# A change to a kernel

A Trainium2 kernel in raw Bass. Each change is traced through the code before it is run; then its result is given, and at the end why.

## The inputs

From the reference program:

~~~python
kernel_name = 'mk_hybrid_d1_jaxref_r8_f18a81'
~~~

The reference program's inputs, by name, type and shape:

~~~text
L0_attn_a_hidden_states: float32 [1, 2048, 256]
L0_attn_a_Wq_idx: float32 [256, 256]
L0_attn_a_bq_idx: float32 [256]
L0_attn_a_Wk_idx: float32 [256, 256]
L0_attn_a_bk_idx: float32 [256]
L0_attn_a_idx_w: float32 [4]
L0_attn_a_w_ctrl: float32 [256]
L0_attn_a_b_ctrl: float32 []
L0_attn_a_Wq: float32 [256, 3072]
L0_attn_a_W_dkv: float32 [256, 128]
L0_attn_a_kv_norm_w: float32 [64]
L0_attn_a_W_ukv: float32 [64, 4096]
L0_attn_a_Wo: float32 [2048, 256]
L0_attn_b_w_dkv: float32 [128, 256]
L0_attn_b_w_q: float32 [256, 256]
L0_attn_b_w_uk: float32 [256, 128]
L0_attn_b_w_uv: float32 [256, 128]
L0_attn_b_w_o: float32 [256, 256]
L0_ffn_gate_w: float32 [256, 8]
L0_ffn_w1: float32 [8, 256, 224]
L0_ffn_w2: float32 [8, 224, 256]
L0_ffn_w3: float32 [8, 256, 224]
L0_ffn_sw1: float32 [256, 224]
L0_ffn_sw2: float32 [224, 256]
L0_ffn_sw3: float32 [256, 224]
L0_ffn_expert_bias: float32 [8]
~~~

## The kernel

This version passes the check below. Parts that the changes do not touch are left out, as marked.

~~~python
from contextlib import ExitStack
import concourse.bass as bass
from concourse import mybir
F32 = mybir.dt.float32
F32R = mybir.dt.float32r
BF16 = mybir.dt.bfloat16
U32 = mybir.dt.uint32
I32 = mybir.dt.int32
ALU = mybir.AluOpType
ACT = mybir.ActivationFunctionType
AX = mybir.AxisListType
P = 128
S = 2048
D = 256
NT = S // P
KC = D // P
CH = 512
NCH = S // CH
LN_EPS = 1e-5
NEG = -1.0e9
HA, DN, DR, DV, RANK = 16, 128, 64, 128, 64
HALF = DR // 2
# ... lines 23 to 29 stand in the diff
SLOPE = 0.0625
KVB = 128
SCALE_B = float(DHB) ** -0.5
R_LO, R_HI2, R_ALIBI, R_MAX = 16, 32, 48, 49
HIDE = -1.0e30
E, HID, TOPK = 8, 224, 2
EE = E + 1
HH = HID // 2
SLOTS = TOPK * S // P + E
GT = 8
TOP = 8
# ... lines 41 to 48 left out
class Chain:
    def __init__(self, eng, sem):
        self.eng, self.sem, self.n = eng, sem, 0
    def step(self, ins):
        ins.then_inc(self.sem, 1)
        self.n += 1
    def wait(self, back=0):
        self.eng.wait_ge(self.sem, self.n - back if back else self.n)
class Phase(ExitStack):
# ... lines 58 to 60 left out
    def sb(self, name, shape, dt=F32):
        return self.enter_context(self.nc.sbuf_tensor(f"{self.tag}_{name}", shape, dt))
    def sem(self, name):
        self.used.append(self.enter_context(self.nc.semaphore(f"{self.tag}_{name}")))
# ... lines 65 to 73 left out
def layernorm(nc, tag, x, xT, bank, ident, mean, rstd):
    DEEP = 4
    with Phase(nc, tag) as phase:
        sb, sem = phase.sb, phase.sem
# ... lines 78 to 89 left out
        with nc.Block() as block:
            @block.vector
            def _(dve):
# ... lines 93 to 110 left out
                chain.step(nc.vector.reciprocal(rstd[:], std[:]))
# ... lines 112 to 119 left out
            def _(act):
                act.wait_ge(var_ready, 1)
                nc.scalar.activation(std[:], var[:], ACT.Sqrt).then_inc(std_ready, 1)
                act.sem_inc(stored, DEEP)
# ... lines 124 to 131 left out
            def _(pe):
                pe.sem_inc(turned, DEEP)
# ... lines 134 to 142 left out
def index_mask(nc, arg, x, xT, psum, bank, const, bias, empty, filled, sent, bias_at, q_rows):
    with Phase(nc, "ix") as phase:
        sb, sem = phase.sb, phase.sem
# ... lines 146 to 158 left out
        with Phase(nc, "ixp") as inner:
# ... lines 160 to 181 left out
            with nc.Block() as block:
# ... lines 183 to 206 left out
                def _(pe):
                    pe.wait_ge(loaded, LOADS * 16)
                    for n in range(HI * NCH):
                        h, c = divmod(n, NCH)
# ... lines 211 to 222 left out
                def _(act):
                    act.wait_ge(loaded, LOADS * 16)
                    for n in range(HI * NCH):
                        h, c = divmod(n, NCH)
# ... lines 227 to 232 left out
                def _(dve):
# ... lines 234 to 239 left out
                    for n in range(HI * NCH):
                        h, c = divmod(n, NCH)
# ... lines 242 to 252 left out
                    chain.step(nc.vector.reciprocal(ez[:], ez[:]))
# ... lines 254 to 280 left out
        for g in range(NT // GT):
# ... lines 282 to 287 left out
            index_threshold(nc, f"ixt{g}", g, arg, xT, bank, const, scores, kth, masked, junk_act, row, flag, aim, shift,
                            places, best, pick, bad_row, unsolved, top, bias, empty, filled, free, q_rows)
def index_scores(nc, tag, g, xT, psum, w_q, b_q, q_stack, k_stack, k_lo, q_alone, relu, weight, scores, high, low):
# ... lines 291 to 294 left out
    def pair(h):
        return psum[:, h * WIDE:(h + 1) * WIDE]
    with Phase(nc, tag) as phase:
# ... lines 298 to 306 left out
        with nc.Block() as block:
# ... lines 308 to 325 left out
            def _(pe):
                for n in range(HI * QC):
                    c, h = divmod(n, HI)
                    for k in range(KC):
                        last = nc.tensor.matmul(pair(h)[:, c * CH:(c + 1) * CH], w_q[:, k, h, :, :].rearrange("p a d -> p (a d)"),
# ... lines 331 to 334 left out
                for u in range(UNITS):
                    t, half = divmod(u, HALVES)
                    if half == 0:
                        pe.wait_ge(staged, 2 * (t + 1))
                    for h in range(HI):
# ... lines 340 to 343 left out
                        for part, (queries, keys) in enumerate(((q_stack[:, h, t * P:(t + 1) * P], k_stack[:, h, :]),
                                                                (q_alone[t % 2][:, h, :], k_lo[:, h // 2, :]))):
                            for c in range(2):
                                cols = slice(half * WIDE + c * CH, half * WIDE + (c + 1) * CH)
                                last = nc.tensor.matmul(pair(h)[:, c * CH:(c + 1) * CH], queries, keys[:, cols],
# ... lines 349 to 351 left out
            def _(act):
                for n in range(HI * QC):
                    c, h = divmod(n, HI)
                    act.wait_ge(projected, n + 1)
                    nc.scalar.activation(q_stack[:, h, c * CH:(c + 1) * CH], pair(h)[:, c * CH:(c + 1) * CH], ACT.Identity,
                                         bias=b_q[:, h:h + 1]).then_inc(high_done, 1)
                for u in range(UNITS):
                    for h in range(HI):
# ... lines 360 to 362 left out
                        nc.scalar.activation(relu[:, h, :], pair(h), ACT.Relu).then_inc(relu_done, 1)
            @block.vector
            def _(dve):
                for n in range(HI * QC):
                    c, h = divmod(n, HI)
                    rows, cols = low(h), slice(c * CH, (c + 1) * CH)
                    dve.wait_ge(high_done, n + 1)
                    nc.vector.scalar_tensor_tensor(out=q_stack[rows, h, cols], in0=pair(h)[rows, c * CH:(c + 1) * CH],
                                                   scalar=b_q[rows, h:h + 1], in1=q_stack[rows, h, cols].bitcast(F32),
                                                   op0=ALU.add, op1=ALU.subtract).then_inc(low_done, 1)
                for u in range(UNITS):
                    t, half = divmod(u, HALVES)
# ... lines 375 to 383 left out
def index_threshold(nc, tag, g, arg, xT, bank, const, scores, kth, masked, junk_act, row, flag, aim, shift, places, best,
                    pick, bad_row, unsolved, top, bias, empty, filled, free, q_rows):
# ... lines 386 to 388 left out
    DEEP = 4
# ... lines 390 to 402 left out
    with Phase(nc, tag) as phase:
# ... lines 404 to 421 left out
        with nc.Block() as block:
# ... lines 423 to 439 left out
            def _(pool):
                pool.wait_ge(heads_in, 6 * 16)
                for n in range(QT):
# ... lines 443 to 449 left out
                    for m, (r, table) in enumerate(((r1, cos), (r2, sin), (r2, cos), (r1, sin))):
# ... lines 451 to 455 left out
            def _(act):
# ... lines 457 to 477 left out
                for j in range(GT):
                    if j:
                        act.wait_ge(zero_step, 2 * j)
                    nc.scalar.activation(junk_act, scores[:, j, :], ACT.Sign,
                                         accum_out=row["signs"][:, j:j + 1]).then_inc(zero_step, 1)
                    act.wait_ge(zero_step, 2 * j + 1)
                    nc.scalar.activation(junk_act, junk_act, ACT.Abs,
                                         accum_out=row["nonzero"][:, j:j + 1]).then_inc(zero_step, 1)
                act.wait_ge(zero_step, 2 * GT)
                heads_store()
                for r in range(PROBES):
                    act.wait_ge(mid_ready, r + 1)
                    for j in range(GT // 2, GT):
                        if j > GT // 2:
                            act.wait_ge(sign_done, r * (GT // 2) + j - GT // 2)
                        nc.scalar.activation(junk_act, scores[:, j, :], ACT.Sign, bias=row["neg_mid"][:, j:j + 1],
                                             accum_out=row["signs"][:, j:j + 1]).then_inc(sign_done, 1)
# ... lines 495 to 499 left out
            def _(pe):
                pe.wait_ge(heads_in, 6 * 16)
                for n in range(HG * KC):
                    h, c = divmod(n, KC)
# ... lines 504 to 508 left out
                for n in range(QT + BEHIND):
                    if n < QT:
                        i, t = divmod(n, NT)
# ... lines 512 to 529 left out
            def _(dve):
# ... lines 531 to 534 left out
                def choose(into, where, value):
                    dve.sem_inc(go, 1)
                    step(nc.vector.copy_predicated(at[into], at[where], at[value]))
                def probe(first):
                    wait()
                    step(scalar(at["part"], at["at_lo"], aim[:, 0:1], None, ALU.subtract))
                    step(tensor(at["step"], at["at_lo"], at["at_hi"], ALU.subtract))
                    wait()
                    step(nc.vector.reciprocal(at["step"], at["step"]))
# ... lines 544 to 552 left out
                    step(tensor(at["step"], at["hi"], at["lo"], ALU.subtract))
                    wait()
                    step(tensor(at["step"], at["step"], at["part"], ALU.mult))
# ... lines 556 to 569 left out
                step(tensor(at["step"], at["high"], at["low"], ALU.subtract))
# ... lines 571 to 598 left out
                before = chain.n
                with dve.Fori(0, PROBES) as r:
                    chain.n = r * PROBE_STEPS + before
                    dve.wait_ge(mid_ready, r + 1)
                    for j in range(GT // 2):
                        chain.wait(back=1 if j else 0)
                        step(scalar(junk[j % 2], scores[:, j, :], row["mid"][:, j:j + 1], 0.0, ALU.is_ge, ALU.add,
                                    accum_out=row["count"][:, j:j + 1]))
# ... lines 607 to 617 left out
                chain.n = before + PROBES * PROBE_STEPS
                wait()
                for j in range(GT):
                    if j < GT // 2:
                        step(scalar(junk[j % 2], scores[:, j, :], row["hi"][:, j:j + 1], None, ALU.is_ge))
                    else:
                        step(scalar(junk[j % 2], scores[:, j, :], row["hi"][:, j:j + 1], 0.0, ALU.is_ge, ALU.add,
                                    accum_out=row["at_hi"][:, j:j + 1]))
# ... lines 626 to 651 left out
                with dve.If(some > 0):
# ... lines 653 to 656 left out
                    with dve.Fori(0, HALVINGS) as r:
# ... lines 658 to 662 left out
                        for j in range(GT):
                            halve.wait()
                            halve.step(scalar(junk[0], scores[:, j, :], row["mid"][:, j:j + 1], 0.0, ALU.is_ge, ALU.add,
                                              accum_out=row["count"][:, j:j + 1]))
# ... lines 667 to 670 left out
                        for into, where in (("lo", "enough"), ("hi", "short")):
                            dve.sem_inc(go, 1)
# ... lines 673 to 693 left out
                step(scalar(filled[:, rows], top[:, rows], 0.5 * NEG, None, ALU.is_ge))
def prepare_a(nc, arg, x, xT, bank, const, k_hi, k_lo, c_stack, w_out, nowhere):
    with Phase(nc, "pa") as phase:
        sb, sem = phase.sb, phase.sem
# ... lines 698 to 728 left out
        with nc.Block() as block:
# ... lines 730 to 795 left out
            def _(dve):
# ... lines 797 to 813 left out
                chain.step(nc.vector.reciprocal(rms[:], rms[:]))
# ... lines 815 to 823 left out
                    nc.vector.tensor_tensor(k_lo[:, part], bank[n][:], k_hi[:, part].bitcast(F32),
                                            ALU.subtract).then_inc(lo_done, 1)
                dve.wait_ge(c_done, 1)
                nc.vector.tensor_tensor(c_stack[:, :, RANK:], keys[:, :, 0:RANK], c_stack[:, :, 0:RANK].bitcast(F32),
                                        ALU.subtract).then_inc(lo_done, 1)
def attention_a(nc, arg, x, xT, bank, const, k_hi, k_lo, c_stack, bias, empty, filled, w_out, nowhere, q_rows):
    NG = HA // GH
    chunks = [(t + 4) // 4 for t in range(NT)]
    QB = [GH * sum(chunks[:t]) for t in range(NT + 1)]
    TB = [t * (t + 1) // 2 for t in range(NT + 1)]
# ... lines 834 to 839 stand in the diff
        q_hi = [sb(f"q_hi{p}", [P, GH * P], F32R) for p in range(2)]
        q_lo = [sb(f"q_lo{p}", [P, GH * P], F32R) for p in range(2)]
        prob = [[sb(f"prob0{h}", [P, S - P])[:] for h in range(GH)],
                [xT[:, h, :] for h in range(KC)] + [sb(f"prob1{h}", [P, S])[:] for h in range(KC, GH)]]
        pt_hi = [sb(f"pt_hi{n}", [P, GH * P], F32R) for n in range(RING)]
        pt_lo = [sb(f"pt_lo{n}", [P, GH * P], F32R) for n in range(RING)]
# ... lines 846 to 853 stand in the diff
        scores_ready = sem("scores_ready")
        scores_out = sem("scores_out")
        take_go = sem("take_go")
        max_ready = sem("max_ready")
        exp_done = sem("exp_done")
        turned = sem("turned")
        pt_hi_done = sem("pt_hi_done")
        pt_lo_done = sem("pt_lo_done")
        pv_done = sem("pv_done")
        kept = sem("kept")
        total_turned = sem("total_turned")
        inv_done = sem("inv_done")
        y_ready = sem("y_ready")
        x_added = sem("x_added")
# ... lines 868 to 901 stand in the diff
                def load(i, t):
                    g = i * NT + t
                    sp.wait_ge(q_lo_done, g + 1)
                    at = slice(g, g + 1) if isinstance(g, int) else bass.ds(g, 1)
                    sp.dma_start(q_row[t % DEEP][:], q_rows[at].rearrange("a p n -> p (a n)")).then_inc(q_in[t % DEEP], 16)
                with sp.Fori(0, NG) as i:
                    for t in range(NT):
                        load(i, t)
            @block.gpsimd
            def _(pool):
                def split_queries(i, t):
                    pool.wait_ge(q_hi_done, i * NT + t + 1)
                    nc.gpsimd.tensor_tensor(q_lo[t % 2][:], q_row[t % DEEP][:], q_hi[t % 2][:].bitcast(F32),
                                            ALU.subtract).then_inc(q_lo_done, 1)
                pool.sem_inc(q_lo_done, DEEP)
                with pool.Fori(0, NG) as i:
                    for t in range(NT):
                        split_queries(i, t)
            @block.tensor
            def _(pe):
                def score(i, t, h, c):
                    g, n = i * NT + t, i * QN + QB[t] + h * chunks[t] + c
                    w = min(CH, (t + 1) * P - c * CH)
                    if h == 0 and c == 0:
                        pe.wait_ge(q_lo_done, g + 1 + DEEP)
                    pe.wait_ge(scores_out, n + 1)
                    out = score_bank[(QB[t] + h * chunks[t] + c) % 2]
                    cols, head = slice(c * CH, c * CH + w), slice(h * P, (h + 1) * P)
                    nc.tensor.matmul(out[:, 0:w], q_hi[t % 2][:, head], k_hi[:, cols], start=True, stop=False)
                    nc.tensor.matmul(out[:, 0:w], q_hi[t % 2][:, head], k_lo[:, cols], start=False, stop=False)
                    nc.tensor.matmul(out[:, 0:w], q_lo[t % 2][:, head], k_hi[:, cols], start=False,
                                     stop=True).then_inc(scores_ready, 1)
                def turn(i, t, j):
                    g, n = i * NT + t, i * TN + TB[t] + j
                    if j == 0:
                        pe.wait_ge(exp_done, g * GH + GH)
                    pe.wait_ge(pt_lo_done, n + 1)
                    for h in range(GH):
                        last = nc.tensor.transpose(turn_bank[(TB[t] + j) % RING][:, h * P:(h + 1) * P],
                                                   prob[t % 2][h][:, j * P:(j + 1) * P], const["ident"][:])
                    last.then_inc(turned, 1)
                def weigh(i, t, j):
                    g, n = i * NT + t, i * TN + TB[t] + j
                    out, ring = out_bank, (TB[t] + j) % RING
                    pe.wait_ge(pt_lo_done, n + 1 + RING)
                    if j == 0:
                        pe.wait_ge(kept, g + 1)
                    nc.tensor.matmul(out[:], c_stack[:, j, :], pt_hi[ring][:], start=j == 0, stop=j == t,
                                     skip_group_check=True)
                    nc.tensor.matmul(out[0:RANK, :], c_stack[:, j, 0:RANK], pt_lo[ring][:], start=False, stop=j == t,
                                     skip_group_check=True).then_inc(pv_done, 1)
                def leave(i, t, pair):
                    g = i * NT + t
                    pe.wait_ge(kept, g + 1 + 1)
                    pe.wait_ge(x_added, g * GH + 2 * pair + 4 * GH)
                    for h in range(2 * pair, 2 * pair + 2):
                        head = i * GH + h
                        last = nc.tensor.matmul(y_bank[:, h % 2 * D:(h % 2 + 1) * D], out_t[:, h * P:(h + 1) * P],
                                                w_out[:, head if isinstance(head, int) else bass.ds(head, 1), :],
                                                start=True, stop=True)
                    last.then_inc(y_ready, 1)
                def before():
                    pe.sem_inc(turned, TN)
                    pe.sem_inc(pv_done, RING)
                    pe.sem_inc(y_ready, GH // 2)
# ... lines 967 to 986 stand in the diff
                    act.wait_ge(q_in[t % DEEP], (i * (NT // DEEP) + t // DEEP + 1) * 16)
                    act.wait_ge(scores_ready, i * QN + (QB[t - 1] if t else QB[NT - 1] - QN) + QN)
                    nc.scalar.activation(q_hi[t % 2][:], q_row[t % DEEP][:], ACT.Copy).then_inc(q_hi_done, 1)
                def exponentials(i, t, h):
                    g, L = i * NT + t, (t + 1) * P
                    act.wait_ge(max_ready, g * GH + h + 1)
                    if h == 0:
# ... lines 994 to 1000 stand in the diff
                    act.wait_ge(pv_done, n + 1)
                    nc.scalar.activation(pt_hi[(TB[t] + j) % RING][:], turn_bank[(TB[t] + j) % RING], ACT.Copy).then_inc(pt_hi_done, 1)
                def keep(i, t):
                    g = i * NT + t
                    act.wait_ge(pv_done, i * TN + TB[t + 1] + RING)
                    act.wait_ge(y_ready, (g + 1) * (GH // 2))
                    nc.scalar.activation(out_t[:], out_bank, ACT.Copy).then_inc(kept, 1)
                def before():
                    act.sem_inc(kept, 1)
                    for t in range(2):
# ... lines 1011 to 1026 stand in the diff
                    g, n = i * NT + t, i * QN + QB[t] + h * chunks[t] + c
                    w = min(CH, (t + 1) * P - c * CH)
                    if h == 0 and c == 0:
                        dve.wait_ge(turned, i * TN + (TB[t - 1] if t else TB[NT - 1] - TN) + TN)
                    dve.wait_ge(scores_ready, n + 1 + QN)
                    dve.sem_inc(take_go, 1)
                    nc.vector.tensor_tensor_reduce(prob[t % 2][h][:, c * CH:c * CH + w],
                                                   score_bank[(QB[t] + h * chunks[t] + c) % 2][:, 0:w],
                                                   bias[:, TRI[t] + c * CH:TRI[t] + c * CH + w], 1.0, -BIG, ALU.add, ALU.max,
                                                   chunk_max[t % 2][:, h, c:c + 1]).then_inc(scores_out, 1)
                    if c == chunks[t] - 1:
                        dve.wait_ge(scores_out, n + 1 + 2)
                        nc.vector.tensor_reduce(neg_max[t % 2][:, h:h + 1], chunk_max[t % 2][:, h, 0:c + 1], AX.X, ALU.max,
                                                negate=True).then_inc(max_ready, 1)
                def split_turned(i, t, j):
                    n = i * TN + TB[t] + j
                    ring = (TB[t] + j) % RING
                    dve.wait_ge(pt_hi_done, n + 1)
                    nc.vector.tensor_tensor(pt_lo[ring][:], turn_bank[(TB[t] + j) % RING], pt_hi[ring][:].bitcast(F32),
                                            ALU.subtract).then_inc(pt_lo_done, 1)
# ... lines 1047 to 1070 stand in the diff
                                                       op0=ALU.mult, op1=ALU.add).then_inc(nowhere_added, 1)
# ... lines 1072 to 1090 stand in the diff
        w_dkv = sb("w_dkv", [P, KC, KVB])
        w_q = sb("w_q", [P, KC, D])
        w_uk = sb("w_uk", [P, D])
        w_uv = sb("w_uv", [P, D])
        c_kv = sb("c_kv", [P, S])
        part = {name: sb(name, [P, KC, S], F32R) for name in ("q_hi", "q_lo", "k_hi", "k_lo")}
        loaded = sem("loaded")
        done = sem("done")
        stored = sem("stored")
        lo_done = sem("lo_done")
# ... lines 1101 to 1103 left out
        FIRST_Q, FIRST_K, FIRST_V, ALL = NCH, NCH + KC * NCH, NCH + 2 * KC * NCH, NCH + 2 * KC * NCH + NT // 2
        with nc.Block() as block:
# ... lines 1106 to 1121 left out
            def _(pe):
                pe.wait_ge(loaded, 4 * 16)
                for n in range(ALL):
# ... lines 1125 to 1133 left out
                    elif n < FIRST_K:
                        m, c = divmod(n - FIRST_Q, NCH)
# ... lines 1136 to 1138 left out
                    elif n < FIRST_V:
                        m, c = divmod(n - FIRST_K, NCH)
# ... lines 1141 to 1150 left out
            def _(act):
                for n in range(ALL):
# ... lines 1153 to 1156 left out
                    elif n < FIRST_V:
                        m, c = divmod((n - FIRST_Q) % (KC * NCH), NCH)
# ... lines 1159 to 1166 left out
            def _(dve):
                for n in range(FIRST_Q, FIRST_V):
                    m, c = divmod((n - FIRST_Q) % (KC * NCH), NCH)
# ... lines 1170 to 1175 left out
def attention_b(nc, arg, x, xT, psum, bank, const, stash, values):
    GB = 4
    NG = HB // GB
    DEEP, LATE = 4, 5
# ... lines 1180 to 1185 left out
    ALL = NG * NQ
    EVENTS = NG * NCH
    def order():
        steps = []
        def scores(m):
            return [("s", m, h) for h in (1, 0, 3, 2)] if m < ALL else []
        def turns(m):
            return [("turn", m // NQ * NCH + ENDS.index(m % NQ))] if 0 <= m < ALL and m % NQ in ENDS else []
        for m in range(LEAD):
            steps += scores(m) + turns(m - 1)
        for i in range(ALL + 3):
            fresh = scores(i + LEAD)
            for h in range(GB):
                if i < ALL:
                    steps.append(("t", i, h))
                steps += fresh[h:h + 1]
            if 1 <= i <= ALL:
                steps += [("weigh", i - 1, h) for h in range(GB)]
                if (i - 1) % NQ in ENDS:
                    steps.append(("keep", (i - 1) // NQ * NCH + ENDS.index((i - 1) % NQ)))
            steps += turns(i + LEAD - 1)
            if i >= 2 and (i - 2) % NQ in ENDS and (i - 2) // NQ < NG:
                steps.append(("flip", (i - 2) // NQ * NCH + ENDS.index((i - 2) % NQ)))
        return steps
    STEPS = order()
    SLOT = {what: n for n, what in enumerate(w for w in STEPS if w[0] in ("t", "turn", "flip"))}
    PIECE = {what: n for n, what in enumerate(w for w in STEPS if w[0] == "s")}
    SLOTS_USED, PAIRS = len(SLOT), len(PIECE) // 2
    with Phase(nc, "ab") as phase:
        sb, sem = phase.sb, phase.sem
        q_stack = [[sb(f"q_stack{p}{n}", [P, S], F32R) for n in range(2)] for p in range(2)]
        k_stack = [[sb(f"k_stack{p}{n}", [P, S], F32R) for n in range(2)] for p in range(2)]
        after = sb("after", [P, 2, 2, P], BF16)
# ... lines 1219 to 1227 left out
        inv = [sb(f"inv{p}", [P, HB, 1]) for p in range(DEEP)]
# ... lines 1229 to 1244 left out
        inv_done = sem("inv_done")
# ... lines 1246 to 1257 left out
        with nc.Block() as block:
            @block.sync
            def _(sp):
# ... lines 1261 to 1276 left out
                for g in range(2, NG):
                    stage(g)
            @block.gpsimd
            def _(pool):
                pool.wait_ge(same_loaded, 16)
                for p in range(2):
                    for n in range(2):
                        for half in range(2):
                            for which, stack in enumerate((q_stack, k_stack)):
# ... lines 1286 to 1288 left out
                for e in range(EVENTS):
                    g, c = divmod(e, NCH)
                    pool.wait_ge(t_taken, SLOT[("turn", e)] + 1)
# ... lines 1292 to 1296 left out
            def _(pe):
                def score(m, h):
                    g, (t, part) = m // NQ, S_QUADS[m % NQ]
                    w, piece = min(CH, (t + 1) * P - part * CH), PIECE[("s", m, h)]
                    out, at = s_bank[piece // 2 % 2 * 2 + h % 2], slice(base(h), base(h) + R_MAX)
                    q, k = q_stack[g % 2][h // 2], k_stack[g % 2][h // 2]
                    if m % NQ == 0:
                        pe.wait_ge(staged[g % 2], (g // 2 + 1) * STAGE * 16)
                    if piece >= 4 and piece % 2 == 0:
                        pe.wait_ge(s_used, piece // 2 - 1)
                    diag = part == t // 4
                    if diag:
                        here = slice(base(h), base(h) + 64)
                        for a in range(2):
                            nc.tensor.matmul(out[:, w - P:w], halves[here, a, :], after[here, 0, a, :],
                                             start=a == 0, stop=False, skip_group_check=True)
                    nc.tensor.matmul(out[:, 0:w], q[at, t * P:(t + 1) * P], k[at, part * CH:part * CH + w],
                                     start=not diag, stop=True, skip_group_check=True).then_inc(s_ready, 1)
                def turn_max(e):
                    slot = SLOT[("turn", e)]
# ... lines 1317 to 1339 left out
                def weigh(i, h):
                    g, (c, kb) = i // NQ, T_QUADS[i % NQ]
                    e, q0 = g * NCH + c, max(c * CH, kb * P)
                    w = (c + 1) * CH - q0
                    pe.wait_ge(t_taken, SLOT[("t", i, h)] + 1)
                    if kb == 0 and h == 0 and e >= 1:
                        pe.wait_ge(kept, e)
                    at = q0 - c * CH
                    last = nc.tensor.matmul(o_bank[32 * h:32 * h + DHB + 1, at:at + w], values[:, g * GB + h, kb, :],
                                            prob[i % 2][h][:, 0:w], start=kb == 0, stop=kb == 4 * c + 3,
                                            skip_group_check=True)
                    if h == GB - 1:
                        last.then_inc(pv_done, 1)
# ... lines 1353 to 1370 left out
                for what in STEPS:
                    if what[0] == "s":
                        score(*what[1:])
                    elif what[0] == "t":
                        transposed_score(*what[1:])
                    elif what[0] == "turn":
                        turn_max(what[1])
                    elif what[0] == "weigh":
                        weigh(*what[1:])
                    elif what[0] == "flip":
# ... lines 1381 to 1396 left out
            def _(act):
# ... lines 1398 to 1404 left out
                def negate(e):
                    slot = SLOT[("turn", e)]
# ... lines 1407 to 1411 left out
                def keep(e):
                    g, c = divmod(e, NCH)
                    act.wait_ge(pv_done, g * NQ + ENDS[c] + 1)
                    if e >= 2:
                        act.wait_ge(t_ready, SLOT[("flip", e - 2)] + 1)
                    nc.scalar.activation(o_rows[e % 2][:], o_bank, ACT.Copy).then_inc(kept, 1)
                def store_sums(e):
                    (g, c), slot = divmod(e, NCH), SLOT[("flip", e)]
# ... lines 1420 to 1424 left out
                for what in STEPS:
                    if what[0] == "t":
                        exponential(*what[1:])
                    elif what[0] == "turn":
                        negate(what[1])
                    elif what[0] == "keep":
                        keep(what[1])
                    elif what[0] == "flip":
# ... lines 1433 to 1440 left out
            def _(dve):
# ... lines 1442 to 1445 left out
                def maxima(m, h):
                    (t, part), piece = S_QUADS[m % NQ], PIECE[("s", m, h)]
                    pair, at = piece // 2, 4 * h + t % 4
# ... lines 1449 to 1451 left out
                    nc.vector.tensor_reduce(part_max[e % 2][:, at:at + 5:4, part], s_pair[pair % 2][:, :, 0:w],
                                            AX.X, ALU.max).then_inc(s_used, 1)
                    if m % NQ in ENDS and h == 2:
                        dve.wait_ge(s_used, pair + 1)
                        if e >= 2:
                            dve.wait_ge(t_ready, SLOT[("turn", e - 2)] + 1)
# ... lines 1458 to 1463 left out
                for t in range(NT + LATE):
                    p = t % DEEP
                    if t < NT:
                        nc.vector.reciprocal(inv[p][:], o_sums[:, t, :, DHB:]).then_inc(inv_done, 1)
# ... lines 1468 to 1471 left out
                    if t < NT:
                        dve.wait_ge(inv_done, t + 1)
                        if t >= DEEP:
                            dve.wait_ge(o_turned, t - DEEP + 1)
                        nc.vector.tensor_tensor(o[p].rearrange("p (h d) -> p h d", d=DHB), o_sums[:, t, :, 0:DHB],
                                                inv[p][:].to_broadcast([P, HB, DHB]), ALU.mult).then_inc(o_done, 1)
def route(nc, tag, arg, xT, bank, const, rstd, w13, w2, load, slot, gate, owner):
    with Phase(nc, tag) as phase:
        sb, sem = phase.sb, phase.sem
        gate_w = sb("gate_w", [P, KC, E])
        prior = sb("prior", [P, E])
        before = sb("before", [P, P])
# ... lines 1484 to 1490 left out
        total = sb("total", [P, NT, E])
# ... lines 1492 to 1505 left out
        exp_done = sem("exp_done")
        chosen_done = sem("chosen_done")
        counted = sem("counted")
        with nc.Block() as block:
            @block.sync
            def _(sp):
                sp.dma_start(gate_w[:], arg["gate_w"].rearrange("(c p) e -> p c e", p=P)).then_inc(gate_in, 16)
                sp.dma_start(prior[:], arg["expert_bias"].partition_broadcast(P)).then_inc(gate_in, 16)
                sp.dma_start(before[:], arg["before"]).then_inc(gate_in, 16)
                sp.dma_start(number[:], arg["slot_number"].partition_broadcast(P)).then_inc(gate_in, 16)
                if load:
                    for c in range(KC):
                        rows = slice(c * P, (c + 1) * P)
                        for n, (routed, shared) in enumerate((("w1", "sw1"), ("w3", "sw3"))):
# ... lines 1520 to 1530 left out
            def _(pe):
# ... lines 1532 to 1538 left out
                nc.tensor.matmul(bank[6][:, 0:NT * E], before[:], chosen[:].rearrange("p t e -> p (t e)"),
# ... lines 1540 to 1543 left out
            def _(act):
                act.wait_ge(shifted, 1)
                nc.scalar.activation(prob[:], prob[:], ACT.Exp).then_inc(exp_done, 1)
            @block.vector
            def _(dve):
# ... lines 1549 to 1557 left out
                dve.wait_ge(exp_done, 1)
                step(reduce(top[:], prob[:], AX.X, ALU.add))
                wait()
                step(nc.vector.reciprocal(top[:], top[:]))
# ... lines 1562 to 1579 left out
                step(scalar(total[:], bank[5][:, 0:NT * E].rearrange("p (t e) -> p t e", e=E), float(S), None, ALU.mult))
                wait()
                step(copy(so_far[0][:], total[:]))
# ... lines 1583 to 1597 left out
                end, next_end = ends
                for far in (1, 2, 4):
                    step(tensor(next_end[:, far:], end[:, far:], end[:, :E - far], ALU.add))
                    step(copy(next_end[:, :far], end[:, :far]))
                    wait()
                    end, next_end = next_end, end
                step(tensor(tiles[:], end[:], tiles[:], ALU.subtract))
                step(tensor(place[:], now[:], total[:], ALU.subtract))
# ... lines 1606 to 1624 left out
                step(tensor(passed[:], number[:].unsqueeze(2).to_broadcast(shape), end[:].unsqueeze(1).to_broadcast(shape), ALU.is_ge))
# ... lines 1626 to 1630 left out
def experts(nc, tag, arg, x, xT, bank, const, mean, rstd, w13, w2, load, sent, done, store=None):
    with Phase(nc, tag) as phase:
        sb, sem = phase.sb, phase.sem
# ... lines 1634 to 1637 left out
        ALL = NT + SLOTS
# ... lines 1639 to 1664 left out
        def walk(eng, step):
            for n in range(4):
                step(0, n, n)
            with eng.Fori(1, NT // 4) as i:
                for n in range(4):
                    step(i, n, 4 + n)
            for n in range(8):
                step(NT // 4 + n // 4, n % 4, NT + n)
            with eng.Fori(NT // 4 + 2, ALL // 4) as i:
                for n in range(4):
                    step(i, n, NT + 8 + n)
            for n in range(3):
                step(ALL // 4, n, ALL + n)
        def there(like, lag, first=0, last=ALL):
# ... lines 1679 to 1682 left out
        with nc.Block() as block:
            @block.gpsimd
            def _(pool):
                for k in range(TOPK * NT):
                    t, m = divmod(k, TOPK)
# ... lines 1688 to 1723 left out
            def _(pe):
# ... lines 1725 to 1748 left out
                def turn(n, tile):
                    pe.wait_ge(h_done, tile + 1 + 2)
                    pe.wait_ge(h_t_done, tile + 1)
                    for c in range(2):
                        last = nc.tensor.transpose(turn_bank[n % 2][0:HH, c * P:(c + 1) * P],
                                                   h[n % 2][:, c * HH:(c + 1) * HH], const["ident"][:])
                    last.then_inc(turned, 1)
# ... lines 1756 to 1762 left out
                pe.sem_inc(flipped, 4)
                pe.sem_inc(up_done, 2)
                pe.sem_inc(turned, 2)
                pe.sem_inc(down_done, 2)
                def expert(like):
                    return slice(E, E + 1) if like < NT else bass.ds(owners[like], 1)
                def step(i, n, like):
                    tile = i * 4 + n
                    if n == 0:
                        know(i, like)
                    if there(like, 0, NT):
                        flip(i, n, tile)
                    if there(like, 1):
                        up(n + 1, tile - 1, expert(like - 1))
                    if there(like, 2):
                        turn(n, tile - 2)
                    if there(like, 3):
                        down(n + 1, tile - 3, expert(like - 3))
                walk(pe, step)
            @block.scalar
            def _(act):
                act.sem_inc(xs_done, 2)
                act.sem_inc(h_t_done, 2)
# ... lines 1786 to 1795 left out
                def step(i, n, like):
                    tile = i * 4 + n
                    if there(like, 0):
                        place(i, n, tile, like < NT)
                    if there(like, 1):
                        act.wait_ge(up_done, tile - 1 + 1 + 2)
                        act.wait_ge(h_done, tile - 1 + 1)
                        nc.scalar.activation(silu[(n + 1) % 2][:], up_bank[(n + 1) % 2][:, 0:HID],
                                             ACT.Silu).then_inc(silu_done, 1)
                    if there(like, 2):
                        act.wait_ge(turned, tile - 2 + 1 + 2)
                        act.wait_ge(down_done, tile - 2 + 1)
                        nc.scalar.activation(h_t[n % 2][:], turn_bank[n % 2][0:HH, 0:2 * P].rearrange("p (c n) -> p c n", c=2),
                                             ACT.Copy).then_inc(h_t_done, 1)
                walk(act, step)
            @block.vector
            def _(dve):
                dve.sem_inc(h_done, 2)
                dve.sem_inc(y_taken, 2)
# ... lines 1815 to 1824 left out
                def take(i, n, tile, shared):
                    y = y_bank[n % 2][:, 0:D]
                    dve.wait_ge(down_done, tile + 1 + 2)
                    if shared:
                        at = tile if isinstance(tile, int) else bass.ds(tile, 1)
                        here = x[:, at, :] if isinstance(tile, int) else x[:, at, :].rearrange("p a d -> p (a d)")
                        nc.vector.tensor_tensor(here, here, y, ALU.add).then_inc(y_taken, 1)
                    else:
                        if not isinstance(i, int) or i > NT // 4:
                            dve.wait_ge(stored[n], (i - NT // 4) * 16)
                        nc.vector.tensor_copy(rows_out[n][:], y).then_inc(y_taken, 1)
                def step(i, n, like):
                    tile = i * 4 + n
                    if there(like, 0, 0, NT):
                        send(i, n, tile)
                    if there(like, 1):
                        dve.wait_ge(silu_done, tile - 1 + 1)
                        dve.wait_ge(turned, tile - 1 + 1)
                        nc.vector.tensor_tensor(h[(n + 1) % 2][:], up_bank[(n + 1) % 2][:, HID:2 * HID],
                                                silu[(n + 1) % 2][:], ALU.mult).then_inc(h_done, 1)
                    if there(like, 3):
                        take(i + (n - 3) // 4, (n - 3) % 4, tile - 3, like - 3 < NT)
                walk(dve, step)
# ... lines 1848 to 1852 left out
def program(nc, arg, out):
    with ExitStack() as ctx:
        def sb(name, shape, dt=F32, scope=None):
            return (scope or ctx).enter_context(nc.sbuf_tensor(name, shape, dt))
# ... lines 1857 to 1879 left out
        with ExitStack() as a:
# ... lines 1881 to 1883 left out
            filled = sb("filled", [P, NT], F32, a)
            q_rows = nc.dram_tensor("q_rows", (HA // GH * NT, P, GH * P), F32, kind="Internal").ap()
            index_mask(nc, arg, x, xT, psum, bank, const, bias, empty, filled, sent, bias_at, q_rows)
# ... lines 1887 to 1892 left out
            attention_a(nc, arg, x, xT, bank, const, k_hi, k_lo, c_stack, bias, empty, filled, w_out, nowhere, q_rows)
# ... lines 1894 to 1906 left out
def kernel(**inputs):
# ... lines 1908 to 1938 left out
    lay["before"] = np.where(row < col, 1.0, 0.0).astype(np.float32)
    lay["slot_number"] = np.arange(SLOTS, dtype=np.float32)
    lay["causal"] = np.where(col <= row, 0.0, NEG).astype(np.float32)
    after = np.stack([np.where(col > row, HIDE, 0.0), np.where(row > col, HIDE, 0.0)])
# ... lines 1943 to 1957 left out
~~~

## The check

Each version is built for the chip and then run in the instruction-level simulator with its race detector on. The run must end, and the outputs must be finite and agree with the reference within bounds. A version can fail by a data race, a semaphore race, a deadlock, NaN or inf, wrong values, a read of memory that it has not written, or a refusal by the build. The simulator fills memory that was never written with NaN and refuses most reads of bytes that still belong to an earlier tile. The race detector takes semaphore waits and drains, with what follows from them, as order. Queue order serves between TensorE's matmuls and transposes, except in the row-tile case below; on another engine it does not order a compute instruction's write after an earlier compute instruction's read, whatever the distance. It also counts as data races, when nothing orders them, two engines on one PSUM bank and 32-partition quadrant, reads included; two matmuls from different row tiles of one tiling mode into one bank and quadrant; and two Pool instructions in which different Q7 cores both read or both write the same 16 partitions, the cores being counted from each operand's start partition. A wait on an engine's compute instruction covers its earlier compute instructions. Most reads of SBUF or PSUM bytes last written under another tensor's name are refused, padding included.

## Change 1, to the kernel above

~~~diff
--- before.py
+++ after.py
@@ -23,7 +23,7 @@
 HI, DI = 4, 64
 RMS_EPS = 1e-6
 GH = 4
-LAG, SPLIT_AT, SCORES_BY, Y_AT = 3, 0.4, 0.75, (0.1, 0.3)
+LAG, SPLIT_AT, SCORES_BY, Y_AT, INVERT_AT = 3, 0.4, 0.75, (1.1, 2.1), 0.9
 SCALE_A = 1.0 / float(DN + DR) ** 0.5
 HB = 16
 DHB = D // HB
@@ -834,6 +834,7 @@
     QN, TN = QB[NT], TB[NT]
     RING = 4
     DEEP = 4
+    SUMS = 4
     with Phase(nc, "aa") as phase:
         sb, sem = phase.sb, phase.sem
         q_row = [sb(f"q_row{p}", [P, GH * P]) for p in range(DEEP)]
@@ -846,8 +847,8 @@
         out_t = sb("out_t", [P, GH * P])
         chunk_max = [sb(f"chunk_max{p}", [P, GH, NCH]) for p in range(2)]
         neg_max = [sb(f"neg_max{p}", [P, GH]) for p in range(2)]
-        total = [sb(f"total{p}", [P, GH]) for p in range(2)]
-        inv = [sb(f"inv{p}", [P, GH]) for p in range(2)]
+        total = [sb(f"total{p}", [P, GH]) for p in range(SUMS)]
+        inv = [sb(f"inv{p}", [P, GH]) for p in range(SUMS)]
         q_in = [sem(f"q_in{p}") for p in range(DEEP)]
         q_hi_done = sem("q_hi_done")
         q_lo_done = sem("q_lo_done")
@@ -868,34 +869,34 @@
         nowhere_added = sem("nowhere_added")
         score_bank, turn_bank, out_bank = bank[0:2], bank[2:2 + RING], bank[6]
         y_bank = bank[7]
-        def plan(t, left, scored, split):
+        def events(last):
             todo = []
-            for j in range(t + 1):
-                todo.append((j / (t + 1), ("turn", j)))
-                todo.append(((j + LAG) / (t + 1) + 2e-6, ("weigh", j)))
-            if left:
-                todo += [(Y_AT[pair], ("y", pair)) for pair in range(GH // 2)]
-            if scored:
-                n = GH * chunks[(t + 1) % NT]
-                for k in range(n):
-                    todo.append(((k + 0.5) / n * SCORES_BY, ("score", *divmod(k, chunks[(t + 1) % NT]))))
-            if split:
-                todo.append((SPLIT_AT, ("split",)))
+            for t in range(NT):
+                for j in range(t + 1):
+                    todo.append((TB[t] + j, ("turn", t, j)))
+                    todo.append((TB[t] + j + LAG + 2e-6, ("weigh", t, j)))
+                end = TB[t] + t + LAG
+                todo.append((end + 3e-6, ("keep", t)))
+                todo.append((TB[t] + INVERT_AT, ("invert", t)))
+                todo += [(end + Y_AT[pair] if t < NT - 1 else TN + NT, ("y", t, pair)) for pair in range(GH // 2)]
+                if not last or t + 1 < NT:
+                    n = GH * chunks[(t + 1) % NT]
+                    for k in range(n):
+                        todo.append((TB[t] + (k + 0.5) / n * SCORES_BY * (t + 1),
+                                     ("score", t + 1, *divmod(k, chunks[(t + 1) % NT]))))
+                if not last or t + 2 < NT:
+                    todo.append((TB[t] + SPLIT_AT * (t + 1), ("split", t + 2)))
             return [what for _, what in sorted(todo, key=lambda one: one[0])]
         def behind(steps, lags):
             mine = [(n + lags[what[0]], n, what) for n, what in enumerate(steps) if what[0] in lags]
             return [what for _, _, what in sorted(mine)]
-        def walk(eng, before, step, finish):
-            def passes(i, last):
-                for t in range(NT):
-                    ahead = [(i + (t + n) // NT, (t + n) % NT) for n in (1, 2)]
-                    there = [not last or t + n < NT for n in (1, 2)]
-                    step(i, t, ahead, plan(t, t > 0, *there))
-                finish(i)
+        def at(i, t):
+            return i + t // NT, t % NT
+        def walk(eng, before, run):
             before()
             with eng.Fori(0, NG - 1) as i:
-                passes(i, False)
-            passes(NG - 1, True)
+                run(i, events(False))
+            run(NG - 1, events(True))
         with nc.Block() as block:
             @block.sync
             def _(sp):
@@ -967,20 +968,17 @@
                     pe.sem_inc(scores_ready, QN)
                     for h in range(GH):
                         score(0, 0, h, 0)
-                def step(i, t, ahead, steps):
+                def run(i, steps):
                     for what in steps:
                         if what[0] == "score":
-                            score(*ahead[0], *what[1:])
+                            score(*at(i, what[1]), *what[2:])
                         elif what[0] == "turn":
-                            turn(i, t, what[1])
+                            turn(i, *what[1:])
                         elif what[0] == "weigh":
-                            weigh(i, t, what[1])
+                            weigh(i, *what[1:])
                         elif what[0] == "y":
-                            leave(i, t - 1, what[1])
-                def finish(i):
-                    for pair in range(GH // 2):
-                        leave(i, NT - 1, pair)
-                walk(pe, before, step, finish)
+                            leave(i, *what[1:])
+                walk(pe, before, run)
             @block.scalar
             def _(act):
                 def split_queries(i, t):
@@ -994,7 +992,7 @@
                         act.wait_ge(inv_done, g + 1)
                     nc.scalar.activation(prob[t % 2][h][:, 0:L], prob[t % 2][h][:, 0:L], ACT.Exp,
                                          bias=neg_max[t % 2][:, h:h + 1],
-                                         accum_out=total[t % 2][:, h:h + 1]).then_inc(exp_done, 1)
+                                         accum_out=total[t % SUMS][:, h:h + 1]).then_inc(exp_done, 1)
                 def split_turned(i, t, j):
                     n = i * TN + TB[t] + j
                     act.wait_ge(turned, n + 1 + TN)
@@ -1011,16 +1009,17 @@
                         split_queries(0, t)
                     for h in range(GH):
                         exponentials(0, 0, h)
-                def step(i, t, ahead, steps):
-                    for what in behind(steps, {"split": 0, "score": 4, "turn": 0}):
+                def run(i, steps):
+                    for what in behind(steps, {"split": 0, "score": 4, "turn": 0, "keep": 0}):
                         if what[0] == "split":
-                            split_queries(*ahead[1])
+                            split_queries(*at(i, what[1]))
                         elif what[0] == "turn":
-                            split_turned(i, t, what[1])
-                        elif what[2] == chunks[ahead[0][1]] - 1:
-                            exponentials(*ahead[0], what[1])
-                    keep(i, t)
-                walk(act, before, step, lambda i: None)
+                            split_turned(i, *what[1:])
+                        elif what[0] == "keep":
+                            keep(i, what[1])
+                        elif what[3] == chunks[what[1] % NT] - 1:
+                            exponentials(*at(i, what[1]), what[2])
+                walk(act, before, run)
             @block.vector
             def _(dve):
                 def take(i, t, h, c):
@@ -1047,24 +1046,24 @@
                 def invert(i, t):
                     g = i * NT + t
                     dve.wait_ge(exp_done, g * GH + GH)
-                    dve.wait_ge(x_added, (g - 1) * GH + 4 * GH)
-                    nc.vector.reciprocal(inv[t % 2][:], total[t % 2][:]).then_inc(total_turned, 1)
+                    dve.wait_ge(x_added, (g + 1) * GH)
+                    nc.vector.reciprocal(inv[t % SUMS][:], total[t % SUMS][:]).then_inc(total_turned, 1)
                     dve.wait_ge(total_turned, g + 1)
-                    nc.vector.tensor_scalar(inv[t % 2][:], inv[t % 2][:], filled[:, t:t + 1], None,
+                    nc.vector.tensor_scalar(inv[t % SUMS][:], inv[t % SUMS][:], filled[:, t:t + 1], None,
                                             ALU.mult).then_inc(inv_done, 1)
                 def add(i, t, pair):
                     g = i * NT + t
                     dve.wait_ge(y_ready, (g + 1) * (GH // 2) + pair + 1)
-                    dve.wait_ge(inv_done, g + 1 + 2)
+                    dve.wait_ge(inv_done, g + 1 + SUMS)
                     for h in range(2 * pair, 2 * pair + 2):
                         dve.wait_ge(x_added, g * GH + h + 4 * GH)
                         nc.vector.scalar_tensor_tensor(out=x[:, t, :], in0=y_bank[:, h % 2 * D:(h % 2 + 1) * D],
-                                                       scalar=inv[t % 2][:, h:h + 1], in1=x[:, t, :],
+                                                       scalar=inv[t % SUMS][:, h:h + 1], in1=x[:, t, :],
                                                        op0=ALU.mult, op1=ALU.add).then_inc(x_added, 1)
                 def before():
                     dve.sem_inc(scores_out, 2)
                     dve.sem_inc(pt_lo_done, RING)
-                    dve.sem_inc(inv_done, 2)
+                    dve.sem_inc(inv_done, SUMS)
                     dve.sem_inc(x_added, 4 * GH)
                     for t in range(NT):
                         nc.vector.scalar_tensor_tensor(out=x[:, t, :], in0=nowhere[:], scalar=empty[:, t:t + 1], in1=x[:, t, :],
@@ -1072,19 +1071,17 @@
                     dve.wait_ge(nowhere_added, NT)
                     for h in range(GH):
                         take(0, 0, h, 0)
-                def step(i, t, ahead, steps):
-                    invert(i, t)
-                    for what in behind(steps, {"score": 0, "turn": 3, "y": 1}):
+                def run(i, steps):
+                    for what in behind(steps, {"score": 0, "turn": 3, "invert": 0, "y": 1}):
                         if what[0] == "score":
-                            take(*ahead[0], *what[1:])
+                            take(*at(i, what[1]), *what[2:])
                         elif what[0] == "turn":
-                            split_turned(i, t, what[1])
+                            split_turned(i, *what[1:])
+                        elif what[0] == "invert":
+                            invert(i, what[1])
                         else:
-                            add(i, t - 1, what[1])
-                def finish(i):
-                    for pair in range(GH // 2):
-                        add(i, NT - 1, pair)
-                walk(dve, before, step, finish)
+                            add(i, *what[1:])
+                walk(dve, before, run)
 def prepare_b(nc, arg, xT, bank, stash, values):
     with Phase(nc, "pb") as phase:
         sb, sem = phase.sb, phase.sem
~~~

### Trace

1. Hunks in order.
   - Constants: `Y_AT` becomes (1.1, 2.1), and `INVERT_AT` = 0.9 is new.
   - `SUMS = 4`: `total` and `inv` go from 2 to 4 slots of `[P, GH]`.
   - `plan` (one list per tile) becomes `events` (one list per pass over all 16 tiles). `walk` takes a single `run`, and `at(i, t)` wraps the tile index.
   - PE: `run` replaces `step`/`finish`. It issues score, turn, weigh and y, touching banks 0-7, `turned`, `pv_done` and `y_ready`.
   - ACT: `accum_out` goes to `total[t % SUMS]`. `run` sorts split, score (lag 4), turn and keep over the whole pass.
   - DVE: `invert` and `add` use `% SUMS`, with new counts on `x_added` and `inv_done`. `invert` becomes an event, and turn has lag 3.

2. Space and names. Four more `[P, 4]` F32 tiles take 16 bytes of data per partition each, so growth is small. `at` inside `load` is local to that function, so it does not hide the new `at`. The tuples match their consumers: `("score", t+1, h, c)` goes to `score(*at(i, what[1]), *what[2:])`, and `("y", t, pair)` to `leave(i, t, pair)`. For t+1 = 16, `at` gives (i+1, 0). These all close.

3. Is a `total` slot overwritten before it is read? `exponentials` at h = 0 waits `inv_done >= g+1`. The semaphore starts at SUMS = 4, so the wait needs g-3 inverts, numbers 0 to g-4. Slot `t % 4` was last read by invert(g-4). With NT = 16 a multiple of 4, the slots continue across passes. This closes.

4. Is an `inv` slot overwritten while `add` still reads it? `invert` waits `x_added >= (g+1)*GH`, which starts at 16.
   - For g = 3 it needs 16 and passes at once. For g = 4 it needs 20, which is all four adds of tile 0. In general it covers the adds of g-4.
   - `add` waits `inv_done >= g+1+SUMS`, which is its own invert.
   - In DVE order y(0,1) is at time 5.1 and invert(4) at 10.9, so the adds come first. The last tile's y is at TN+NT = 152, before the next pass's invert(3). This closes.

5. `neg_max[t % 2]` and `prob[t % 2]` still have two slots. Does the looser `inv_done` wait expose them? `take` waits `turned` up to `TB[t-1]` plus the initial TN, which covers every turn through tile t-2. Each first turn waits `exp_done` for its whole tile, so the exponentials of t-2 have finished. This closes.

6. keep against leave. `keep(t)` on ACT waits `y_ready >= 2(g+1)`, with 2 given at the start, so it needs both y of tile t-1.
   - keep(1) is at 5.000003 while y(0,1) is at 5.1, so ACT waits there for a later PE event.
   - PE's y(0,1) needs keep(0) at 3.000003 and the adds of y(0,0) at 4.1. weigh(2,0), which needs keep(1), comes at 6.000002, after y(0,1).
   - These two waits form no cycle by themselves. What remains is whether ACT and PE meet each other's waits in a consistent order from the start.

7. The first trip of the pass list, with TB[0] = 0, TB[1] = 1 and chunks[1] = 1. Scores of tile 1 fall at (k+0.5)/4*0.75 = 0.094, 0.281, 0.469, 0.656. The split is at 0.4, invert(0) at 0.9, turn(1,0) at 1. Weigh(0,0) comes only at 3.000002. The indices are:
   - 0 turn(0,0)
   - 1 score(1,0)
   - 2 score(1,1)
   - 3 split(2)
   - 4 score(1,2)
   - 5 score(1,3)
   - 6 invert(0)
   - 7 turn(1,0)

8. ACT sorts with `{"split": 0, "score": 4, "turn": 0, "keep": 0}`. The keys are turn(0,0) 0, split(2) 3, exp(1,0) 5, exp(1,1) 6, turn(1,0) 7, exp(1,2) 8, exp(1,3) 9. ACT therefore issues `split_turned(0,1,0)` ahead of the exponentials for heads 2 and 3 of tile 1. Is that harmless?

9. `split_turned` for (1,0) has n = TB[1]+0 = 1 and runs `act.wait_ge(turned, n + 1 + TN)`, needing 138. PE starts `turned` at TN = 136 and turn(0,0) brings 137. Only PE's turn(1,0) can bring 138.

10. PE's `turn` at j = 0 runs `pe.wait_ge(exp_done, g * GH + GH)`, needing 8 for g = 1. The printed `before` functions give `exp_done` no starting amount: ACT raises `kept`; PE raises `turned`, `pv_done`, `y_ready` and `scores_ready`; DVE raises `scores_out`, `pt_lo_done`, `inv_done` and `x_added`. The increments come from `exponentials`: four for tile 0 in `before`, then exp(1,0) and exp(1,1), for a total of 6. The missing two are exp(1,2) and exp(1,3), queued on ACT behind the wait of step 9. The Trainium skill's PSUM page says ScalarE queues are strict FIFO, so ACT cannot pass over that wait.

11. Could the old code have had the same cycle? There `behind` ran on one tile's list. Lag 4 pushed the late exponentials past that tile's own turns at most, and all of them were emitted before the next tile's list. Turn(1,0) stood in the next list, after exp(1,3). The pass-wide list removed that flush.

12. Is it only tile 1? For tile 2, score(2,2) is index 12, turn(1,1) 13, score(2,3) 14, turn(2,0) 15. The exponential keys are 16 and 18, against 15 for the turn. The same cycle would recur there.

13. DVE does not break the cycle. Its turn(0,0) has key 3 and needs `pt_hi_done` from ACT's first split, which is issued. Its invert(0) needs `exp_done` 4 and `x_added` 4, both met. The takes for tile 1 produce `max_ready` for heads 2 and 3, but ACT never reaches those waits.

14. Weighing. The slot counts of steps 3 to 5 hold. The cycle of steps 8 to 10 is fixed by the semaphores on every schedule and is met in the first pass, right after tile 0: ACT waits for `turned` 138 and PE waits for `exp_done` 8. No race was found on the way. The forecast is a hang.

Verdict before the run: it deadlocks (chance of passing: 3 in 100).

### Result

The version deadlocked.

~~~text
DeadlockException: Deadlock detected!
simulate(): machine quiescent with 6 timeline(s) still parked — deadlock:
  Core 0: ACT waits for PE, PE waits for ACT.
  The program has branches, so an instruction said to be still to come may never run.
  Core 0: ACT is stuck at I-10087 (RegisterAlu, just before kernel.py:1000): aa_turned (Sem204) is 137 and must be >= 138. PE I-5429 (Matmult, kernel.py:941) adds 1 on each pass of its loop, and PE is stuck in that loop at I-5467; 271 more instructions would add to it.
  Core 0: PE is stuck at I-5467 (RegisterAlu, just before kernel.py:941): aa_exp_done (Sem203) is 6 and must be >= 8. ACT I-10078 (Activation, kernel.py:993) adds 1 on each pass of its loop, and ACT is stuck in that loop at I-10087; 123 more instructions would add to it.
  Core 0: PL is stuck at I-5335 (TensorTensor, kernel.py:915): aa_q_hi_done (Sem197) is 3 and must be >= 4. ACT I-10065 (Activation, kernel.py:987) adds 1 on each pass of its loop, and ACT is stuck in that loop at I-10087; 29 more instructions would add to it.
  Core 0: DVE is stuck at I-12282 (EventSemaphore, just before kernel.py:1032): aa_scores_ready (Sem199) is 168 and must be >= 169. PE I-5440 (Matmult, kernel.py:933) adds 1 on each pass of its loop, and PE is stuck in that loop at I-5467; 315 more instructions would add to it.
  Core 0: SP is stuck at I-28424 (FusedRegOps, just before kernel.py:907): aa_q_lo_done (Sem198) is 7 and must be >= 8. PL I-5323 (TensorTensor, kernel.py:915) adds 1 on each pass of its loop, and PL is stuck in that loop at I-5335; 15 more instructions would add to it.
~~~

## Trying a fix

Steps 8 to 10 found it: ACT awaits `aa_turned` 138, standing at 137; PE awaits `aa_exp_done` 8, standing at 6. `behind` must place each tile's exponentials before that tile's first turn. Capping their delay there keeps the pass-wide list and mends step 12's tile 2 too.

~~~diff
--- before.py
+++ after.py
@@ -889,5 +889,9 @@
             return [what for _, what in sorted(todo, key=lambda one: one[0])]
         def behind(steps, lags):
-            mine = [(n + lags[what[0]], n, what) for n, what in enumerate(steps) if what[0] in lags]
+            first = {what[1]: n for n, what in enumerate(steps) if what[0] == "turn" and what[2] == 0}
+            def place(n, what):
+                late = n + lags[what[0]]
+                return min(late, first.get(what[1], late)) if what[0] == "score" else late
+            mine = [(place(n, what), n, what) for n, what in enumerate(steps) if what[0] in lags]
             return [what for _, _, what in sorted(mine)]
         def at(i, t):
~~~

A capped score ties with `("turn", t, 0)` and sorts ahead by its smaller index, so all four exponentials precede that wait. Tile 16 has no turn in its list and is flushed at its end. DVE's turn lag of 3 stays below the four places to the matching weigh. The remaining risk is `keep(1)`, which waits for the later y(0,1); nothing that PE needs before y(0,1) stands behind `keep(1)` on ACT. No count or space changes, so a pass is likely. Chance of passing: 91 in 100.

The patched version passed the check.

The patched version ended and passed, so the cap cures the fault; it was not run on a chip. It also confirms that ACT's wait in `keep(1)` closes no cycle. It keeps the pass-wide list and gives up only the part of the lag that would carry an exponential past its tile's first turn. The cap adds no wait. The run does not show whether a smaller lag would also have done. One clause of the try is wrong: the exponentials of tile 16 are not held to the end of the list. They keep their lag of four places, and the last of them comes out with turns of tile 15 still to follow, which is still ahead of the next pass's first turn.

## Why change 1 failed

The deciding rule is in-order issue on ACT: the Trainium skill's PSUM page calls the ScalarE queue strict FIFO, so a key set by `behind` is also a dependency. Before the change, the end of each per-tile list flushed the lagged exponentials ahead of the next tile's turns. On DVE the score lag is 0, so the cap does not move its order. The same waits would hang a chip (not run).

The trace in hindsight. Steps 8 to 10 decided it. The message bears out their semaphore values, though it does not print the keys, and it names ACT and PE as the pair.

The doubt left open in step 6, whether ACT and PE meet each other's waits in a consistent order, is settled: they did not, though at turn(1,0) and not at `keep`.

Step 12's recurrence at tile 2 was never reached in the failing run, but its recount holds, and the cap covers that tile too. The failing run stopped too early to test the slot counts of steps 3 to 5; the patched version ran to the end with those counts unchanged, and no race was reported. No step rested on left-out lines.

To carry over. When per-tile instruction lists that are reordered by fixed lags are merged into one longer list, recompute each in-order engine's sorted keys at every tile boundary, since the places between a producer and the wait differ from tile to tile, and check that no producer is pushed behind a wait that needs it through another engine.
